# Regrouping the token tiles for the final layer norm and output store after the mixture of experts

A Trainium2 kernel in raw Bass, reviewed for correctness before it was run.

## The reference

~~~python
import numpy as np
import jax
import jax.numpy as jnp
def _softmax(x, axis=-1):
    return jax.nn.softmax(x, axis=axis)
def _gelu(x):
    return jax.nn.gelu(x, approximate=True)
def _silu(x):
    return jax.nn.silu(x)
def _sigmoid(x):
    return jax.nn.sigmoid(x)
def _layernorm(x, axis=-1, eps=1e-05):
    m = jnp.mean(x, axis=axis, keepdims=True)
    v = jnp.var(x, axis=axis, keepdims=True)
    return (x - m) / jnp.sqrt(v + eps)
def _scatter_add(tgt, idx, src, axis=0):
    return tgt.at[idx].add(src)
def _segment_sum(src, seg, n):
    return jax.ops.segment_sum(src, seg, n)
kernel_name = 'mk_decoder_postln_d1_seqx_r2_ef28ba'
def setup_inputs(seed: int=0):
    np.random.seed(seed)
    _w = jnp.asarray
    def _rec_inputs():
        import jax
        import jax.numpy as jnp
        _rk = jax.random.key(seed)
        x = -0.0002928 + 1 * jax.random.normal(jax.random.fold_in(_rk, 1), (8, 224, 512), jnp.float32)
        _lenS = 224 - jax.random.randint(jax.random.fold_in(_rk, 7), (8,), 0, max(1, 224 // 4) + 1, jnp.int32)
        _lenS2 = 750 - jax.random.randint(jax.random.fold_in(_rk, 8), (8,), 0, max(1, 750 // 4) + 1, jnp.int32)
        _ctx_1024P = jax.random.normal(jax.random.fold_in(_rk, 11), (8, 16, 512), jnp.float32)
        _ctx_1024c = jax.random.dirichlet(jax.random.fold_in(_rk, 511), 0.3 * jnp.ones((16,), jnp.float32), (8, 750))
        _ctx_1024t = jnp.einsum('bsk,bkd->bsd', _ctx_1024c, _ctx_1024P)
        _ctx_1024t = _ctx_1024t * jax.lax.rsqrt(jnp.mean(jnp.square(_ctx_1024t)) + 1e-12) * 0.953939
        ctx_1024 = -1.39393e-06 + 0.999914 * (_ctx_1024t + 0.3 * jax.random.normal(jax.random.fold_in(_rk, 611), (8, 750, 512), jnp.float32))
        _validS = jnp.arange(224)[None, :] < _lenS[:, None]
        _validS2 = jnp.arange(750)[None, :] < _lenS2[:, None]
        _causal = jnp.tril(jnp.ones((224, 224), dtype=bool))
        mask_BxSxS2_bf0 = jnp.logical_not(jnp.ones((8, 224, 750), dtype=bool))
        return (x, ctx_1024, mask_BxSxS2_bf0)
    x, ctx_1024, mask_BxSxS2_bf0 = _rec_inputs()
    def _L0_attn_setup():
        import jax, jax.numpy as jnp
        import numpy as np
        import math
        D_MODEL = 512
        NUM_HEADS = 16
        B, L = (2, 1024)
        PERIODS = (1.0, 30.0)
        WEIGHTS = (0.8, 0.4)
        SIGMAS = (0.5, 2.0)
        def _gaussian_mask(length):
            idx = jnp.arange(length, dtype=jnp.float32)
            delta = jnp.abs(idx[:, None] - idx[None, :])
            mask = jnp.zeros_like(delta)
            for p, w, sigma in zip(PERIODS, WEIGHTS, SIGMAS):
                if p < 0.2:
                    continue
                mask = mask + w * jnp.exp(-(delta - p) ** 2 / (2.0 * sigma ** 2))
            return mask
        key = jax.random.key(seed)
        ks = jax.random.split(key, 10)
        s = 1.0 / math.sqrt(D_MODEL)
        inp = {'x': jax.random.normal(ks[0], (B, L, D_MODEL), dtype=jnp.float32), 'Wq': jax.random.normal(ks[1], (D_MODEL, D_MODEL), dtype=jnp.float32) * s, 'bq': jax.random.normal(ks[2], (D_MODEL,), dtype=jnp.float32) * 0.01, 'Wk': jax.random.normal(ks[3], (D_MODEL, D_MODEL), dtype=jnp.float32) * s, 'bk': jax.random.normal(ks[4], (D_MODEL,), dtype=jnp.float32) * 0.01, 'Wv': jax.random.normal(ks[5], (D_MODEL, D_MODEL), dtype=jnp.float32) * s, 'bv': jax.random.normal(ks[6], (D_MODEL,), dtype=jnp.float32) * 0.01, 'Wo': jax.random.normal(ks[7], (D_MODEL, D_MODEL), dtype=jnp.float32) * s, 'bo': jax.random.normal(ks[8], (D_MODEL,), dtype=jnp.float32) * 0.01, 'prior_lambda': jnp.asarray(2.0, dtype=jnp.float32)}
        return inp
    _L0_attn_all = _L0_attn_setup()
    _L0_attn_in = {k: v for k, v in _L0_attn_all.items() if k in ('Wq', 'bq', 'Wk', 'bk', 'Wv', 'bv', 'Wo', 'bo', 'prior_lambda')}
    del _L0_attn_all
    def _L0_xattn_setup():
        import jax, jax.numpy as jnp
        import numpy as np
        NUM_HEADS = 16
        NEG_INF = float('-inf')
        key = jax.random.key(seed)
        ks = jax.random.split(key, 8)
        B, S, D = (2, 1024, 512)
        return {'query': jax.random.normal(ks[0], (B, S, D), jnp.float32), 'key': jax.random.normal(ks[1], (B, S, D), jnp.float32), 'value': jax.random.normal(ks[2], (B, S, D), jnp.float32), 'attention_mask': jnp.zeros((B, S, S), dtype=bool), 'Wq': jax.random.normal(ks[3], (D, D), jnp.float32) * D ** (-0.5), 'Wk': jax.random.normal(ks[4], (D, D), jnp.float32) * D ** (-0.5), 'Wv': jax.random.normal(ks[5], (D, D), jnp.float32) * D ** (-0.5), 'Wout': jax.random.normal(ks[6], (D, D), jnp.float32) * D ** (-0.5), 'b_out': jnp.zeros((D,), jnp.float32), 'is_causal': 1}
    _L0_xattn_all = _L0_xattn_setup()
    _L0_xattn_in = {k: v for k, v in _L0_xattn_all.items() if k in ('Wq', 'Wk', 'Wv', 'Wout', 'b_out')}
    del _L0_xattn_all
    def _L0_ffn_setup():
        import jax, jax.numpy as jnp
        import numpy as np
        D_MODEL = 512
        NUM_EXPERTS = 8
        TOP_K = 2
        key = jax.random.key(seed)
        ks = jax.random.split(key, 5)
        scale = 1.0 / np.sqrt(D_MODEL)
        x = jax.random.normal(ks[0], (4, 1024, D_MODEL), dtype=jnp.float32)
        We = jax.random.uniform(ks[1], (NUM_EXPERTS, D_MODEL, D_MODEL), jnp.float32, -scale, scale)
        be = jax.random.uniform(ks[2], (NUM_EXPERTS, D_MODEL), jnp.float32, -scale, scale)
        Wg = jax.random.uniform(ks[3], (NUM_EXPERTS, D_MODEL), jnp.float32, -scale, scale)
        bg = jax.random.uniform(ks[4], (NUM_EXPERTS,), jnp.float32, -scale, scale)
        return {'x': x, 'We': We, 'be': be, 'Wg': Wg, 'bg': bg}
    _L0_ffn_all = _L0_ffn_setup()
    _L0_ffn_in = {k: v for k, v in _L0_ffn_all.items() if k in ('We', 'be', 'Wg', 'bg')}
    del _L0_ffn_all
    return {'x': x, 'ctx_1024': ctx_1024, 'mask_BxSxS2_bf0': mask_BxSxS2_bf0, 'L0_attn_Wq': _L0_attn_in['Wq'], 'L0_attn_bq': _L0_attn_in['bq'], 'L0_attn_Wk': _L0_attn_in['Wk'], 'L0_attn_bk': _L0_attn_in['bk'], 'L0_attn_Wv': _L0_attn_in['Wv'], 'L0_attn_bv': _L0_attn_in['bv'], 'L0_attn_Wo': _L0_attn_in['Wo'], 'L0_attn_bo': _L0_attn_in['bo'], 'L0_attn_prior_lambda': _L0_attn_in['prior_lambda'], 'L0_xattn_Wq': _L0_xattn_in['Wq'], 'L0_xattn_Wk': _L0_xattn_in['Wk'], 'L0_xattn_Wv': _L0_xattn_in['Wv'], 'L0_xattn_Wout': _L0_xattn_in['Wout'], 'L0_xattn_b_out': _L0_xattn_in['b_out'], 'L0_ffn_We': _L0_ffn_in['We'], 'L0_ffn_be': _L0_ffn_in['be'], 'L0_ffn_Wg': _L0_ffn_in['Wg'], 'L0_ffn_bg': _L0_ffn_in['bg']}
def reference(x, ctx_1024, mask_BxSxS2_bf0, L0_attn_Wq, L0_attn_bq, L0_attn_Wk, L0_attn_bk, L0_attn_Wv, L0_attn_bv, L0_attn_Wo, L0_attn_bo, L0_attn_prior_lambda, L0_xattn_Wq, L0_xattn_Wk, L0_xattn_Wv, L0_xattn_Wout, L0_xattn_b_out, L0_ffn_We, L0_ffn_be, L0_ffn_Wg, L0_ffn_bg):
    import jax
    import jax.numpy as jnp
    def _L0_attn_ref(x, Wq, bq, Wk, bk, Wv, bv, Wo, bo, prior_lambda):
        import jax, jax.numpy as jnp
        import numpy as np
        import math
        D_MODEL = 512
        NUM_HEADS = 16
        B, L = (2, 1024)
        PERIODS = (1.0, 30.0)
        WEIGHTS = (0.8, 0.4)
        SIGMAS = (0.5, 2.0)
        def _gaussian_mask(length):
            idx = jnp.arange(length, dtype=jnp.float32)
            delta = jnp.abs(idx[:, None] - idx[None, :])
            mask = jnp.zeros_like(delta)
            for p, w, sigma in zip(PERIODS, WEIGHTS, SIGMAS):
                if p < 0.2:
                    continue
                mask = mask + w * jnp.exp(-(delta - p) ** 2 / (2.0 * sigma ** 2))
            return mask
        Bx, Lx, D = x.shape
        H = NUM_HEADS
        hd = D // H
        def split_heads(t):
            return t.reshape(Bx, Lx, H, hd).transpose(0, 2, 1, 3)
        Q = split_heads(x @ Wq.T + bq)
        K = split_heads(x @ Wk.T + bk)
        V = split_heads(x @ Wv.T + bv)
        scores = jnp.einsum('bhqd,bhkd->bhqk', Q, K) / math.sqrt(hd)
        scores = scores + prior_lambda * _gaussian_mask(Lx)[None, None, :, :]
        attn = jax.nn.softmax(scores, axis=-1)
        out = jnp.einsum('bhqk,bhkd->bhqd', attn, V)
        out = out.transpose(0, 2, 1, 3).reshape(Bx, Lx, D)
        return out @ Wo.T + bo
    def _L0_xattn_ref(query, key, value, attention_mask, Wq, Wk, Wv, Wout, b_out, is_causal):
        import jax, jax.numpy as jnp
        import numpy as np
        NUM_HEADS = 16
        NEG_INF = float('-inf')
        B, q_len, D = query.shape
        k_len = key.shape[1]
        H = NUM_HEADS
        dk = D // H
        q = (query @ Wq.T).reshape(B, q_len, H, dk).transpose(0, 2, 1, 3)
        k = (key @ Wk.T).reshape(B, k_len, H, dk).transpose(0, 2, 1, 3)
        v = (value @ Wv.T).reshape(B, k_len, H, dk).transpose(0, 2, 1, 3)
        scores = jnp.einsum('bhqd,bhkd->bhqk', q, k) / jnp.sqrt(jnp.float32(dk))
        if is_causal:
            causal = jnp.triu(jnp.ones((q_len, k_len), dtype=bool), k=1)
            scores = jnp.where(causal, NEG_INF, scores)
        scores = jnp.where(attention_mask[:, None, :, :], NEG_INF, scores)
        attn = jax.nn.softmax(scores, axis=-1)
        attn = jnp.where(jnp.isnan(attn), 0.0, attn)
        out = jnp.einsum('bhqk,bhkd->bhqd', attn, v)
        out = out.transpose(0, 2, 1, 3).reshape(B, q_len, D)
        return out @ Wout.T + b_out
    def _L0_ffn_ref(x, We, be, Wg, bg):
        import jax, jax.numpy as jnp
        import numpy as np
        D_MODEL = 512
        NUM_EXPERTS = 8
        TOP_K = 2
        B, S, D = x.shape
        xf = x.reshape(-1, D)
        gate_logits = xf @ Wg.T + bg
        topk_vals, topk_idx = jax.lax.top_k(gate_logits, TOP_K)
        gate_w = jax.nn.softmax(topk_vals, axis=-1)
        all_out = jnp.einsum('nd,ehd->neh', xf, We) + be
        sel = jnp.take_along_axis(all_out, topk_idx[:, :, None], axis=1)
        out = jnp.sum(sel * gate_w[:, :, None], axis=1)
        return out.reshape(B, S, D)
    x = _layernorm(x + _L0_attn_ref(x, L0_attn_Wq, L0_attn_bq, L0_attn_Wk, L0_attn_bk, L0_attn_Wv, L0_attn_bv, L0_attn_Wo, L0_attn_bo, L0_attn_prior_lambda), axis=-1)
    x = _layernorm(x + _L0_xattn_ref(x, ctx_1024, ctx_1024, mask_BxSxS2_bf0, L0_xattn_Wq, L0_xattn_Wk, L0_xattn_Wv, L0_xattn_Wout, L0_xattn_b_out, 1), axis=-1)
    x = _layernorm(x + _L0_ffn_ref(x, L0_ffn_We, L0_ffn_be, L0_ffn_Wg, L0_ffn_bg), axis=-1)
    return x
_drawn_inputs = setup_inputs
def setup_inputs(seed=0):
    import zlib
    import numpy as np
    out = dict(_drawn_inputs(seed))
    spreads = {'L0_xattn_b_out': (0.0, 0.1)}
    factors = {'L0_attn_bq': 3.749, 'L0_attn_bk': 8.0, 'L0_ffn_be': 3.354}
    for name, (base, spread) in spreads.items():
        noise = np.random.default_rng([zlib.crc32(name.encode()), seed]).standard_normal(out[name].shape)
        drawn = base * np.exp(spread * noise) if base else spread * noise
        out[name] = jnp.asarray(drawn.astype(out[name].dtype))
    for name, factor in factors.items():
        out[name] = (out[name] * factor).astype(out[name].dtype)
    return out
~~~

## The kernel before

This version passed the check below.

Parts that the change does not touch are left out, as marked.

~~~python
from contextlib import ExitStack
import concourse.bass as bass
from concourse import mybir
F32 = mybir.dt.float32
F32R = mybir.dt.float32r
I32 = mybir.dt.int32
U32 = mybir.dt.uint32
U8 = mybir.dt.uint8
BF16 = mybir.dt.bfloat16
ALU = mybir.AluOpType
ACT = mybir.ActivationFunctionType
B, S, D = 8, 224, 512
H, HD = 16, 32
NE, TOP = 8, 8
P = 128
KC = D // P
HC = P // HD
T = 112
NT = S // T
STEPS = 2 * B
TOKENS = B * S
MT = TOKENS // P
ST = 2 * TOKENS // P + NE - 1
EARLY = 8
GROUPS = ((0, EARLY), (EARLY, MT))
FOURS = ((0, 4), (4, 8), (8, 12), (12, 14))
LOADS = ((0, 4), (4, 8), (8, 10), (10, 12), (12, 14))
ROOT = float(HD) ** 0.5
SCALE = 1.0 / ROOT
EPS = 1e-5
MASKED = -1.0e30
LOWEST = -3.0e38
RSQRT_MAGIC = float(0x5F3759DF)
LT, LC, LV = 3, 4, 5
DRAIN = H + LV
P_RING = 4
TURN_SLOTS = {"self": {("x", 0): 0, ("x", 1): 1},
              "cross": {("c", 0): 0, ("c", 1): 1, ("x", 0): 1, ("x", 1): 2}}
OUT_SLOTS = (2, 5)
ATT_SLOT = (3, 5)
STACK_DMAS = 12
LN_OPS = 15
SELF_SLOT = {"k": 1, "q": 0, "v": 2, "o": 3}
CROSS_SLOT = {"k": 4, "q": 0, "v": 5, "o": 1}
EXPERT = 6
# ... lines 46 to 52 left out
JOBS = weight_jobs()
JOBS_AT = {}
# ... lines 55 to 115 left out
def decoder_layer(nc, a, out):
    with ExitStack() as ctx:
        def sb(name, shape, dt=F32, stack=ctx):
            return stack.enter_context(nc.sbuf_tensor(name, shape, dt))
        def sem(name):
            return ctx.enter_context(nc.semaphore(name))
        x1_dram = nc.dram_tensor("x1_rows", (B, S, D), F32).ap()
        x2_dram = nc.dram_tensor("x2_rows", (B, S, D), F32).ap()
        sorted_dram = nc.dram_tensor("sorted_rows", (ST * P, D), F32).ap()
        products_dram = nc.dram_tensor("product_rows", (ST * P, D), F32).ap()
# ... lines 126 to 221 left out
        def bank(name):
            return ctx.enter_context(nc.psum_tensor(name, [P, 512], F32))
# ... lines 224 to 297 left out
        FILLS = (("k", 0), ("q", 0), ("k", 1), ("q", 1))
        PLANE = {"q": 0, "k": 2}
# ... lines 300 to 695 left out
                if n == 0:
                    fill_done(dve, i - 1, kind, "p", 3, False)
                for what, f in leaves_at(end, n - 1):
                    if (what, f) != ("p", 3):
                        fill_done(dve, i, nxt, what, f, False)
                if before and n == ATT_SLOT[0] + 1:
                    attended_split(dve, i - 1, before, 0, False)
                if before and n == ATT_SLOT[1] + 1:
                    attended_split(dve, i - 1, before, 1, False)
                for (what, f), slot in end.items():
                    if slot == n - 1 and what in ("o", "O") and f >= 2:
                        dve_add_rows(dve, i - 2 if what == "o" else i - 1, f - 2)
                for what, step in (("o", i - 2), ("O", i - 1)):
                    if (what, 3) in end and (what == "O" or before2) and 2 <= n - end[(what, 3)] <= 6:
                        at = n - end[(what, 3)] - 1
                        for k in range((at - 1) * 3, at * 3):
                            dve_ln_op(dve, step, k)
                if not nxt and n == H - 1:
                    attended_split(dve, i, kind, 0, False)
                if not nxt and n == H + 2:
                    gate_logits(dve, 0)
            if not nxt:
                attended_split(dve, i, kind, 1, False)
        def pool_norm(pool, i, kind, n):
            r = n % P_RING
            pool.wait_ge(recip_ready, head(i, n))
            if cross(kind):
                for qt in range(NT):
                    w = key_tiles(kind, qt) * T
                    last = nc.gpsimd.tensor_tensor(probs[:, r, qt, 0:w], probs[:, r, qt, 0:w],
                                                   recip[:, r, qt:qt + 1].broadcast_to((T, w)), ALU.mult)
            else:
                last = nc.gpsimd.tensor_tensor(
                    probs[:, r], probs[:, r],
                    recip[:, r, :].rearrange("p (a b) -> p a b", b=1).broadcast_to((T, NT, S)), ALU.mult)
            last.then_inc(normed, 1)
        def pool_residual(pool, i, kind):
            pool.wait_ge(residual_in, i * 16 + 16)
            b = out_bias[:, 1 if cross(kind) else 0, :].rearrange("p (a b) -> p a b", a=1).broadcast_to((T, NT, D))
            nc.gpsimd.tensor_tensor(residual[:, :, :], residual[:, :, :], b, ALU.add).then_inc(residual_ready, 1)
        def pool_mask(pool, s):
            wait_alone(pool, (mask_in, (s - B) * 16 + 16), (biased, head(s - 1, 7)))
            nc.gpsimd.tensor_scalar(mask_bias[:, :, :], mask_u8[:, :, :], MASKED, None, ALU.mult).then_inc(bias_scaled, 1)
            wait_alone(pool, (bias_scaled, s - B + 1))
            nc.gpsimd.affine_select(out=mask_bias[:, :, :], in_=mask_bias[:, :, :], compare_op=ALU.is_ge,
                                    fill=MASKED, base=0, pattern=[[T, NT], [-1, S]],
                                    channel_multiplier=1).then_inc(bias_ready, 1)
        def pool_step(pool, i, kinds):
            before2, before, kind, nxt = kinds
            for n in range(H):
                pool_norm(pool, i, kind, n)
                for m in JOBS_AT.get((i, n), []) if isinstance(i, int) else []:
                    if JOBS[m][3] == "pool":
                        weight_lo(pool, m, "pool")
                if before and n == 8:
                    pool_residual(pool, i - 1, before)
                if nxt and cross(nxt) and n == 10:
                    pool_mask(pool, i + 1)
        def load_matrix(sp, name):
            for matrix, c, slot, _ in JOBS:
                if matrix == name:
                    sp.dma_start(raw_weights[slot][:, 1, c, :], a[name][:, c, :]).then_inc(raw_in[slot][c], 16)
        def load_expert(sp, e):
            sp.dma_start(raw_experts[e][:, 1, :, :], a["experts"][e]).then_inc(expert_in[e], 16)
        def batch_rows(dram, b):
            return dram[b].rearrange("(t p) d -> p t d", p=T)
        def load_sources(sp, s, kind, first):
            if not first:
                sp.wait_ge(x_turned, s * 2)
            if cross(kind):
                sp.wait_ge(rows_stored, (s - B) * 16 + 16)
                sp.dma_start(nat_x[:, :, :], batch_rows(x1_dram, s - B)).then_inc(x_in, 16)
                if not (isinstance(s, int) and s == B):
                    sp.wait_ge(c_turned, (s - B) * 2)
                sp.dma_start(nat_c[:, :, :], a["context"][s - B, 0:S, :].rearrange("(t p) d -> p t d", p=T)).then_inc(c_in, 16)
            else:
                sp.dma_start(nat_x[:, :, :], batch_rows(a["x"], s)).then_inc(x_in, 16)
        def load_residual(sp, i, kind):
            if not (isinstance(i, int) and i == 0):
                sp.wait_ge(rows_added, i * 2)
            src = batch_rows(x1_dram, i - B) if cross(kind) else batch_rows(a["x"], i)
            sp.dma_start(residual[:, :, :], src).then_inc(residual_in, 16)
        def load_mask(sp, s):
            if not (isinstance(s, int) and s == B):
                wait_alone(sp, (bias_scaled, s - B))
            sp.dma_start(mask_u8[:, :, :], a["mask"][s - B, 0:S, 0:S].rearrange("(t p) k -> p t k", p=T)).then_inc(mask_in, 16)
        def stack_unit(sp, s, unit):
            wait_alone(sp, (qk_lo, s * 4 + 2 * unit + 2))
            if unit == 1 or not (isinstance(s, int) and s == 0):
                if not (isinstance(s, int) and s == 0):
                    sp.wait_ge(scored, s * H - (0 if unit else 8))
            for j in range(HC):
                for role, planes in enumerate((slice(0, 3, 2), slice(1, 3), slice(0, 4, 3))):
                    sp.dma_start(stacks[unit][HD * role:HD * role + HD, j, :, :].bitcast(F32),
                                 qk[HD * j:HD * j + HD, planes, :].bitcast(F32)).then_inc(stacked[unit], 16)
        def store_rows(sp, i, kind):
            sp.wait_ge(rows_normed, i + 1)
            dst = batch_rows(x2_dram, i - B) if cross(kind) else batch_rows(x1_dram, i)
            sp.dma_start(dst, rows[:, :, :]).then_inc(rows_stored, 16)
        def place_values(sp, s, unit):
            used = [] if isinstance(s, int) and s == 0 else [(pv_done, head(s - 1, 8 * unit + 7))]
            wait_alone(sp, (v_copied, s * 2 + 2), *used)
            at = slice(unit * D // 2, (unit + 1) * D // 2)
            sp.dma_start(values[:, :, at], values_next[:, :, at]).then_inc(v_placed[unit], 16)
        def double_bias(sp, i):
            wait_alone(sp, (bias_ready, i - B + 1), (biased, i * H))
            sp.dma_start(late_bias[:, :, :], mask_bias[:, :, :]).then_inc(bias_doubled, 16)
        def load_weights(sp, i):
            if i == 0:
                load_matrix(sp, "cross_k")
                load_matrix(sp, "cross_v")
            if i == B - 1:
                sp.wait_ge(qk_full, 4 * B)
                load_matrix(sp, "cross_q")
                load_matrix(sp, "cross_o")
            if i == STEPS - 2:
                sp.wait_ge(v_full, 2 * B)
                load_expert(sp, 0)
                sp.wait_ge(o_full, 2 * B)
                load_expert(sp, 1)
        def sp_step(sp, i, kinds, nxt2):
            before2, before, kind, nxt = kinds
            if isinstance(i, int) and i == B - 1:
                load_weights(sp, i)
            stack_unit(sp, i, 1)
            if cross(kind):
                double_bias(sp, i)
            if isinstance(i, int) and i != B - 1:
                load_weights(sp, i)
            if nxt2:
                load_sources(sp, i + 2, nxt2, False)
            place_values(sp, i, 1)
            if kind == "self" and before:
                rows = ST * P // (B - 1)
                sp.dma_start(sorted_dram[bass.ds((i - 1) * rows, rows), :], a["x"].rearrange("b s d -> (b s) d")[0:rows, :]
                             ).then_inc(filler_in, 16)
            if nxt and cross(nxt):
                load_mask(sp, i + 1)
            if before:
                load_residual(sp, i - 1, before)
            if nxt:
                stack_unit(sp, i + 1, 0)
            if before2:
                store_rows(sp, i - 2, before2)
            if nxt:
                place_values(sp, i + 1, 0)
            else:
                load_tiles(sp, 2)
            if isinstance(i, int) and i == STEPS - 2:
                sp.wait_ge(v_full, 2 * STEPS)
                sp.wait_ge(qk_full, 4 * STEPS - 1)
                load_tiles(sp, 0)
                load_tiles(sp, 1)
        def load_tiles(sp, n):
            lo, hi = LOADS[n]
            sp.wait_ge(rows_stored, 16 * (B + (hi * P + S - 1) // S))
            sp.dma_start(acc[:, lo:hi, :], x2_dram.rearrange("b s d -> (b s) d")[lo * P:hi * P, :].rearrange(
                "(t p) d -> p t d", p=P)).then_inc(acc_in[n], 16)
        def sp_experts(sp):
            load_residual(sp, STEPS - 1, "cross")
            store_rows(sp, STEPS - 2, "cross")
            load_tiles(sp, 3)
            first = TOKENS - S - 12 * P
            sp.dma_start(acc[0:first, 12, :], x2_dram[B - 2, S - first:S, :]).then_inc(acc_in[4], 16)
            sp.wait_ge(rows_normed, STEPS)
            for dst, src in ((acc[first:P, 12, :], rows[0:P - first, 0, :]), (acc[0:T - P + first, 13, :], rows[P - first:T, 0, :]),
                             (acc[T - P + first:P, 13, :], rows[:, 1, :])):
                sp.dma_start(dst, src).then_inc(acc_in[4], 16)
            sp.dma_start(tables_f[:, 0, :], a["before"]).then_inc(tables_in, 16)
            sp.dma_start(tables_f[:, 1, :], a["ones"]).then_inc(tables_in, 16)
            sp.dma_start(tile_iota[:, :], a["tile_iota"]).then_inc(tables_in, 16)
            for r in range(3):
                sp.dma_start(be_raw[r * NE:(r + 1) * NE, :], a["expert_bias"]).then_inc(be_in, 16)
            sp.wait_ge(o_full, 2 * STEPS)
            for e in range(2, 6):
                load_expert(sp, e)
            sp.wait_ge(logits_full, 4)
            for e in range(6, NE):
                load_expert(sp, e)
            sp.wait_ge(be_step, 3)
            sp.dma_start(be_stack[2 * NE:3 * NE, :].bitcast(F32), be_lo[0:NE, :].bitcast(F32)).then_inc(be_stacked, 16)
            for t in range(MT):
                sp.wait_ge(scattered[t], 32)
            sp.wait_ge(bias_full, MT)
            def load(j, s, wait=True):
                if wait:
                    sp.wait_ge(m_turned, MT + j - 1)
                sp.dma_start(rows_x[:, s, :], sorted_dram[bass.ds(j * P, P), :]).then_inc(rows_in[s], 16)
            load(0, 0, False)
            load(1, 1, False)
            with sp.Fori(1, ST // 2) as it:
                for s in range(2):
                    load(it * 2 + s, s)
            load(ST - 1, 0)
            for g, tiles in enumerate(M_GROUPS):
                sp.wait_ge(m_normed, g + 1)
                lo, hi = tiles
                sp.dma_start(out.rearrange("b s d -> (b s) d")[lo * P:hi * P, :].rearrange("(t p) d -> p t d", p=P),
                             acc[:, lo:hi, :]).then_inc(out_stored, 16)
            sp.wait_ge(out_stored, 16 * len(M_GROUPS))
        M_GROUPS = ((0, 4), (4, 8), (8, 12), (12, 14))
        M_LN = LN_OPS - 1
        LATE_JOBS = min(m for m, j in enumerate(JOBS) if j[0] == "e2")
        def tile_bank(t):
            return (proj_bank if t < EARLY else turn_bank)[t % 2]
        def pe_turn_tile(pe, t):
            for n, (lo, _) in enumerate(LOADS):
                if t == lo:
                    pe.wait_ge(acc_in[n], 64 if n == 4 else 16)
            if t < 2:
                pe.wait_ge(rows_added, 2 * (STEPS - 3) + t + 1)
            elif t in (EARLY, EARLY + 1):
                pe.wait_ge(*copies(STEPS - 1, H - 2 + t - EARLY))
            else:
                pe.wait_ge(m_lo, t - 1)
            for c in range(KC):
                last = nc.tensor.transpose(tile_bank(t)[:, c * P:c * P + P], acc[:, t, c * P:c * P + P], ident[:, :])
            last.then_inc(m_turned, 1)
        def pe_logits(pe, g):
            lo, hi = FOURS[g]
            pe.wait_ge(m_lo, hi)
            if g == 0:
                pe.wait_ge(gate_lo, 1)
            pe.wait_ge(rows_added, 2 * (STEPS - 2 if g < 2 else STEPS - 1) + g % 2 + 1)
            run(three_passes(proj_bank[g % 2][0:NE, 0:(hi - lo) * P], lambda hl, c: gate_w[:, hl, c, :],
                             lambda hl, c: x2t[:, lo % EARLY:lo % EARLY + hi - lo, hl, c, :])).then_inc(logits_full, 1)
        def pe_turn_logits(pe, group):
            pe.wait_ge(logits_copied, 2 * group + 2)
            lo, hi = GROUPS[group]
            for t in range(lo, hi):
                last = nc.tensor.transpose(proj_bank[0][:, (t - lo) * NE:(t - lo) * NE + NE],
                                           logits_t[:, t * P:t * P + P], ident[0:NE, 0:NE])
            last.then_inc(logits_turned, 1)
        def pe_last_output(pe, half):
            for h in (2 * half, 2 * half + 1):
                for m in range(6):
                    pe_output_piece(pe, STEPS - 1, "cross", h, m, (logits_added, 1 - h))
        def pe_experts(pe):
            pe_last_output(pe, 0)
            for t in (EARLY, EARLY + 1):
                pe_turn_tile(pe, t)
            pe_last_output(pe, 1)
            for t in range(*LOADS[3]):
                pe_turn_tile(pe, t)
            pe_logits(pe, 2)
            for t in range(*LOADS[4]):
                pe_turn_tile(pe, t)
            pe_logits(pe, 3)
            pe_turn_logits(pe, 1)
            pe.wait_ge(biased, head(STEPS - 1, H - 1))
            pe.wait_ge(chosen_ready, 2)
            cols = MT * NE
            nc.tensor.matmul(score_bank[0][:, 0:cols], before[:, :], chosen[:, :], start=True, stop=False)
            for t in range(1, MT):
                nc.tensor.matmul(score_bank[0][:, t * NE:cols], ones[:, :], chosen[:, 0:cols - t * NE],
                                 start=False, stop=t == MT - 1)
            for t in range(MT):
                last = nc.tensor.matmul(score_bank[0][:, cols:cols + NE], ones[:, :], chosen[:, t * NE:t * NE + NE],
                                        start=t == 0, stop=t == MT - 1)
            last.then_inc(ranked, 1)
            pe.wait_ge(gates_done, 2)
            for f, (lo, hi) in enumerate(FOURS):
                if f >= 2:
                    pe.wait_ge(gates_copied, f - 1)
                for t in range(lo, hi):
                    last = nc.tensor.transpose(turn_bank[f % 2][0:3 * NE, (t - lo) * P:(t - lo) * P + P],
                                               gate_hl[:, t, :].bitcast(F32), ident[:, :])
                last.then_inc(gates_turned, 1)
            pe.wait_ge(logits_added, 2)
            pe.wait_ge(gates_copied, 4)
            pe.wait_ge(be_stacked, 16)
            for t in range(MT):
                if t >= 2:
                    pe.wait_ge(bias_added, t - 1)
                nc.tensor.matmul(proj_bank[t % 2][:, :], gates_t[:, t * P:t * P + P], be_stack[:, :],
                                 start=True, stop=True).then_inc(bias_full, 1)
            pe.wait_ge(bias_added, MT)
            pe.wait_ge(w_lo["dve"], lo_count(len(JOBS) - 1, "dve"))
            pe.wait_ge(w_lo["pool"], lo_count(len(JOBS) - 1, "pool"))
            pe.wait_ge(ends_ready, 1)
            def turn(j, s):
                pe.wait_ge(rows_in[s], j * 8 + (16 - 8 * s))
                pe.wait_ge(m_lo, MT + j - 1)
                for c in range(KC):
                    last = nc.tensor.transpose(turn_bank[s][:, c * P:c * P + P], rows_x[:, s, c * P:c * P + P], ident[:, :])
                last.then_inc(m_turned, 1)
            def product(j, s):
                e = pe.value_load(expert_of[0:1, bass.ds(j, 1)], min_val=0, max_val=NE - 1)
                pe.wait_ge(m_lo, MT + j + 1)
                if not isinstance(j, int) or j >= 2:
                    pe.wait_ge(y_copied, j - 1)
                run(three_passes(proj_bank[s][:, :], lambda hl, c: xt[:, s, hl, c, :],
                                 lambda hl, c: experts[:, bass.ds(e, 1), hl, c, :])).then_inc(product_full, 1)
            turn(0, 0)
            for j in range(2):
                turn(j + 1, 1 - j)
                product(j, j)
            with pe.Fori(1, ST // 2) as it:
                for s in range(2):
                    turn(it * 2 + s + 1, 1 - s)
                    product(it * 2 + s, s)
            product(ST - 1, 0)
        def tile_split(eng, t, is_act):
            ps = tile_bank(t)[:, :].rearrange("p (c n) -> p c n", c=KC)
            if is_act:
                if t == 0:
                    eng.wait_ge(stacked[1], 16 * STACK_DMAS * STEPS)
                eng.wait_ge(m_turned, t + 1)
                nc.scalar.activation(x2t[:, t % EARLY, 0, :, :], ps, ACT.Copy).then_inc(m_hi, 1)
            else:
                eng.wait_ge(m_hi, t + 1)
                nc.vector.tensor_tensor(x2t[:, t % EARLY, 1, :, :], ps, x2t[:, t % EARLY, 0, :, :], ALU.subtract).then_inc(m_lo, 1)
        def act_logits(act, g):
            lo, hi = FOURS[g]
            act.wait_ge(logits_full, g + 1)
            nc.scalar.activation(logits_t[:, lo * P:hi * P], proj_bank[g % 2][0:NE, 0:(hi - lo) * P],
                                 ACT.Copy).then_inc(logits_copied, 1)
        def act_pair_exp(act, group):
            lo, hi = GROUPS[group]
            act.wait_ge(pair_diff, group + 1)
            nc.scalar.activation(pair_w[:, 1, lo:hi], pair_w[:, 0, lo:hi], ACT.Exp).then_inc(pair_exp, 1)
        def act_experts(act):
            for t in range(EARLY, 12):
                tile_split(act, t, True)
            act_norm_rows(act, STEPS - 1)
            act_logits(act, 2)
            act_pair_exp(act, 0)
            for t in range(12, MT):
                tile_split(act, t, True)
            act_logits(act, 3)
            for m in range(LATE_JOBS, LATE_JOBS + 8):
                act_weight_hi(act, m)
            act_pair_exp(act, 1)
            for f, (lo, hi) in enumerate(FOURS):
                act.wait_ge(gates_turned, f + 1)
                nc.scalar.activation(gates_t[:, lo * P:hi * P], turn_bank[f % 2][0:3 * NE, 0:(hi - lo) * P],
                                     ACT.Copy).then_inc(gates_copied, 1)
            for m in range(LATE_JOBS + 8, len(JOBS)):
                act_weight_hi(act, m)
            def hi(j, s):
                act.wait_ge(m_turned, MT + j + 1)
                if not isinstance(j, int) or j >= 2:
                    act.wait_ge(product_full, j - 1)
                nc.scalar.activation(xt[:, s, 0, :, :], turn_bank[s][:, :].rearrange("p (c n) -> p c n", c=KC),
                                     ACT.Copy).then_inc(m_hi, 1)
            def copy(j, s):
                act.wait_ge(product_full, j + 1)
                if not isinstance(j, int) or j >= 2:
                    act.wait_ge(y_stored[s], j * 8 - 8 * s)
                nc.scalar.activation(y_out[:, s, :], proj_bank[s][:, :], ACT.Copy).then_inc(y_copied, 1)
                act.wait_ge(y_copied, j + 1)
                act.dma_start(products_dram[bass.ds(j * P, P), :], y_out[:, s, :]).then_inc(y_stored[s], 16)
            hi(0, 0)
            for j in range(2):
                hi(j + 1, 1 - j)
                copy(j, j)
            with act.Fori(1, ST // 2) as it:
                for s in range(2):
                    hi(it * 2 + s + 1, 1 - s)
                    copy(it * 2 + s, s)
            copy(ST - 1, 0)
            for g, (lo, hi) in enumerate(M_GROUPS):
                act.wait_ge(m_ln, (g + 1) * M_LN)
                for t in range(lo, hi):
                    last = nc.scalar.activation(acc[:, t, :], acc[:, t, :], ACT.Identity,
                                                bias=m_shift[:, t:t + 1], scale=m_rstd[:, t:t + 1])
                last.then_inc(m_normed, 1)
        def pool_experts(pool):
            pool.wait_ge(filler_in, 16 * (B - 1))
            pool.wait_ge(placed, 1)
            for n in range(len(LOADS)):
                pool.wait_ge(acc_in[n], 64 if n == 4 else 16)
            for t in range(MT):
                for k in range(2):
                    at = k * MT + t
                    nc.gpsimd.indirect_dma_start(sorted_dram[:, :], bass.IndirectOffsetOnAxis(ap=place[:, at:at + 1], axis=0),
                                                 acc[:, t, :], None).then_inc(scattered[t], 16)
            pool.wait_ge(product_full, ST)
            for s in range(2):
                pool.wait_ge(y_stored[s], 16 * ((ST + 1 - s) // 2))
            for t in range(MT):
                for k in range(2):
                    at = k * MT + t
                    nc.gpsimd.indirect_dma_start(gathered[:, t, k, :], None, products_dram[:, :],
                                                 bass.IndirectOffsetOnAxis(ap=place[:, at:at + 1], axis=0)).then_inc(gathered_in[t], 16)
        def gate_logits(dve, group):
            lo, hi = GROUPS[group]
            dve.wait_ge(logits_turned, group + 1)
            nc.vector.tensor_tensor(
                logits[:, lo:hi, :], proj_bank[0][:, 0:(hi - lo) * NE].rearrange("p (t e) -> p t e", e=NE),
                gate_bias[:, :].rearrange("p (a e) -> p a e", a=1).broadcast_to((P, hi - lo, NE)),
                ALU.add).then_inc(logits_added, 1)
        def dve_experts(dve):
            links = [0]
            def link(instruction):
                links[0] += 1
                instruction.then_inc(gate_step, 1)
                dve.wait_ge(gate_step, links[0])
            def spread(x, tiles):
                return x.rearrange("p (a b) -> p a b", b=1).broadcast_to((P, tiles.stop - tiles.start, NE))
            def gate_first(g):
# ... lines 1097 to 1222 left out
            for t0 in range(0, MT, 2):
# ... lines 1224 to 1233 left out
                for t in (t0, t0 + 1):
                    dve.wait_ge(added, 2 * t0 + 3 + t - t0)
                    nc.vector.bn_stats(m_stats[:, t, :], acc[:, t, :]).then_inc(m_measured, 1)
                    some_links(2)
                for lo, hi in M_GROUPS:
                    if t0 + 2 == hi:
                        some_links(len(chain))
# ... lines 1241 to 1338 left out
def kernel(**inputs):
# ... lines 1340 to 1364 left out
    for name, value in arrays.items():
        value = np.ascontiguousarray(value)
        named[f"in_{name}"] = value
        aps[name] = nc.dram_tensor(f"in_{name}", value.shape, mybir.dt.from_np(value.dtype), kind="ExternalInput").ap()
    out = nc.dram_tensor("out_rows", (B, S, D), F32, kind="ExternalOutput").ap()
# ... lines 1370 to 1373 left out
~~~

## The change

The last layer norm handles the 14 token tiles in groups: VectorE computes scale and shift for a group, ScalarE applies them, and SP stores the group's rows. The change replaces four groups of 4, 4, 4 and 2 tiles with three groups of 6, 5 and 3. That means one fewer chain of small dependent VectorE operations and one fewer output DMA, while a short last group keeps the tail after the final tile small. The waits on ScalarE and SP take their counts from `M_GROUPS`, so they follow the new partition.

~~~diff
--- before.py
+++ after.py
@@ -892,9 +892,9 @@
                 lo, hi = tiles
                 sp.dma_start(out.rearrange("b s d -> (b s) d")[lo * P:hi * P, :].rearrange("(t p) d -> p t d", p=P),
                              acc[:, lo:hi, :]).then_inc(out_stored, 16)
             sp.wait_ge(out_stored, 16 * len(M_GROUPS))
-        M_GROUPS = ((0, 4), (4, 8), (8, 12), (12, 14))
+        M_GROUPS = ((0, 6), (6, 11), (11, 14))
         M_LN = LN_OPS - 1
         LATE_JOBS = min(m for m, j in enumerate(JOBS) if j[0] == "e2")
         def tile_bank(t):
             return (proj_bank if t < EARLY else turn_bank)[t % 2]
~~~

## The check

The check is the build for the chip, then a run in the instruction-level simulator with its race detector on. The run must end, and the outputs must be finite and agree with the reference within bounds. The ways it can end:

A. it passes
B. a data race: two accesses to the same memory (SBUF, PSUM or DRAM) that nothing orders, a PSUM bank conflict among them
C. a semaphore race: a wait that different increments can meet, or an increment or clear that is not ordered with a wait and can change what the wait sees
D. deadlock or hang: instructions wait on each other for ever, whether the build finds the cycle, the simulator stops, or the run times out
E. NaN or inf turns up in an output or on the way
F. wrong values: finite, but they differ from the reference by more than the check allows
G. a read of memory that was never written or still holds another tile's data, or an access out of bounds
H. the build refuses the kernel: no space, an operand or instruction that the hardware rules do not allow, or a check of the builder such as low-precision accumulation
I. the chip stops the program with an error

## The review, before the run

Only `M_GROUPS` changes. Its visible users are the store loop in `sp_experts`, the normalising loop in `act_experts`, and the chain scheduling in `dve_experts`.

**Coverage.** (0,6), (6,11), (11,14) cover tiles 0 to 13 once, with no gap or overlap. The slices of `acc`, `m_shift` and `m_rstd` stay within 14 tiles.

**SP.** It waits `m_normed` for 1, 2, 3, issues three DMAs, and then waits `out_stored` for 16 * 3 = 48. The counts follow the tuple. Each store reads a disjoint part of `acc` after ScalarE's increment for that group. This is safe if ScalarE gets through all three groups.

**ScalarE.** `act.wait_ge(m_ln, (g + 1) * M_LN)` with `M_LN = LN_OPS - 1` = 14 asks for 14, 28 and 42. VectorE must therefore run three full chains of 14 increments.

**VectorE, the doubtful place.** The loop is `for t0 in range(0, MT, 2)`. A group is picked up only where `if t0 + 2 == hi:` holds.
- `t0 + 2` takes the values 2, 4, 6, 8, 10, 12, 14.
- Before the change, `hi` was 4, 8, 12, 14. All are even, so four chains ran and `m_ln` reached 56, as ScalarE required.
- Now `hi` is 6, 11, 14. Six matches at `t0 = 4` and fourteen at `t0 = 12`. Eleven is odd and never matches.
- The chain for (6,11) is therefore never scheduled. Tiles 6 to 10 still get their `bn_stats`, but nothing turns those into scale and shift.
- Two chains give at most 2 * 14 = 28 increments of `m_ln`. ScalarE's third wait needs 42 and cannot be met.
- SP then waits for ever on `m_normed` at 3, and its final wait for 48 is never reached.

**What comes before that wait.** The chain body is not shown, so there are two cases.
- If its own waits use the group's index, the (11,14) chain expects `m_ln` at 28 or more while it stands at 14. VectorE itself stops, and ScalarE stops at its second wait.
- If they use a running counter, the (11,14) chain lifts `m_ln` to 28. That wrongly releases ScalarE for group 1.
- ScalarE would then read `m_shift[:, 6:11]` and `m_rstd[:, 6:11]`, which no chain wrote. In untouched memory these are NaN, and a finiteness check might stop the run there. In reused memory the values are stale.
- In either case, if nothing stops the run earlier, ScalarE hangs at 42. This is the unsatisfiable semaphore wait that the Trainium skill, "Debugging Trainium Hangs", lists first among kernel-level causes.

**Other items checked.**
- The waits on `added` and the `m_measured` increments depend on `t0` and `t`, not on groups.
- `some_links(2)` only paces a chain. `some_links(len(chain))` drains the old chain before the next starts, so longer gaps between groups do no harm.
- A six-tile group is wider than the old maximum of four. Scratch sized for four tiles would overflow, but `m_shift` and `m_rstd` are indexed by absolute tile, so their MT width suggests the scratch follows suit.
- No PSUM bank, matmul or dtype is touched. The expert loops finish their work as before.
- No new pair of unordered accesses appears: ScalarE rewrites `acc` only after an `m_ln` wait, and SP reads it only after `m_normed`.

The place that deserves least trust is `if t0 + 2 == hi:` against the odd boundary 11. A partition of tiles visited in pairs needs even boundaries, or a test that accepts the first pair reaching `hi`.

Chances: A 2%, B 2%, C 1%, D 66%, E 14%, F 2%, G 11%, H 2%, I 0%.

Forecast: D

## The result

The version read memory that it had not written, or went out of bounds.

~~~text
RuntimeError: Attempt to read data for sbuf tensor m_shift (id: 103) accessed memory that's uninitialized
~~~

## The repair

A later version passed the same check. Against the failing version:

~~~diff
--- before.py
+++ after.py
@@ -887,19 +887,19 @@
                 for s in range(2):
                     load(it * 2 + s, s)
             load(ST - 1, 0)
             for g, tiles in enumerate(M_GROUPS):
                 sp.wait_ge(m_normed, g + 1)
                 lo, hi = tiles
                 sp.dma_start(out.rearrange("b s d -> (b s) d")[lo * P:hi * P, :].rearrange("(t p) d -> p t d", p=P),
                              acc[:, lo:hi, :]).then_inc(out_stored, 16)
             sp.wait_ge(out_stored, 16 * len(M_GROUPS))
-        M_GROUPS = ((0, 6), (6, 11), (11, 14))
+        M_GROUPS = ((0, 6), (6, 10), (10, 14))
         M_LN = LN_OPS - 1
         LATE_JOBS = min(m for m, j in enumerate(JOBS) if j[0] == "e2")
         def tile_bank(t):
             return (proj_bank if t < EARLY else turn_bank)[t % 2]
         def pe_turn_tile(pe, t):
             for n, (lo, _) in enumerate(LOADS):
                 if t == lo:
                     pe.wait_ge(acc_in[n], 64 if n == 4 else 16)
             if t < 2:
~~~

## Why

**The fault.** The new tuple is `M_GROUPS = ((0, 6), (6, 11), (11, 14))`. VectorE walks the tiles in pairs, `for t0 in range(0, MT, 2)`, and takes up a group only at `if t0 + 2 == hi:`. With `MT` = 14, the sum `t0 + 2` is 2, 4, 6, 8, 10, 12 and 14. The bound 6 is met at `t0` = 4 and the bound 14 at `t0` = 12. The bound 11 is odd and is never met. No chain of layer-norm operations is set up for tiles 6 to 10, so their columns of `m_shift` and `m_rstd` get no values.

**How the message comes about.** ScalarE iterates over all three groups, because its loop is `for g, (lo, hi) in enumerate(M_GROUPS)`. For each it waits `act.wait_ge(m_ln, (g + 1) * M_LN)`, with `M_LN` = 15 - 1 = 14.

1. The chain for (0, 6) brings `m_ln` to 14. ScalarE's first wait is met, and it reads columns 0 to 5, which that chain wrote.
2. The next chain to run is the one for (11, 14). Its increments carry `m_ln` on to 28.
3. ScalarE's second wait asks for 28 and is met, although the increments came from another group's chain.
4. ScalarE then issues the activation with `bias=m_shift[:, t:t + 1], scale=m_rstd[:, t:t + 1]` for `t` from 6. Nothing has written that column, and the simulator refuses the read: "sbuf tensor m_shift (id: 103) accessed memory that's uninitialized".

The semaphore counts finished operations and does not name the group that finished. ScalarE takes a count of 28 to mean that groups 0 and 1 are ready, but here it means that groups 0 and 2 are.

In ScalarE's program order this read comes before the wait for 42. Two chains give only 28 increments, so that third wait could never have been met, and SP's wait for `m_normed` at 3 and its final wait for `out_stored` at 48 could not have been met either. The run stopped before ScalarE got that far.

**The repair.** One line changes, to `((0, 6), (6, 10), (10, 14))`. The bounds 6, 10 and 14 are met at `t0` = 4, 8 and 12. Three chains run, every tile's shift and scale are written, and `m_ln` reaches 42. The waits for 14, 28 and 42 again correspond to groups 0, 1 and 2 in order. This removes the cause, and it does not merely silence the check. The later version passed.

The first group keeps its six tiles in the repair, so the wider group is not the fault. The number of groups stays at three, so the SP loop and its final wait for 48 have no part in it.

**What the evidence does not settle.** The body of the chain is left out above. That the second chain raised `m_ln` to 28 is inferred: tiles 0 to 5 have their chain, so the unwritten columns that ScalarE can meet first belong to its second group. The message gives neither an engine nor a column. Whether the failing version would hang at 42 with the check for uninitialised reads off is not run.

## On a chip

By the code, and with the chain's increments inferred as above, a run on a chip would go wrong too: ScalarE would normalise tiles 6 to 10 with whatever `m_shift` and `m_rstd` held, and would then wait for `m_ln` at 42 when only 28 increments come. An unsatisfiable semaphore wait is the first kernel-level cause of a hang in the Trainium skill's "Debugging Trainium Hangs". No run on a chip is shown.

## The review in hindsight

The review named the cause exactly: "Eleven is odd and never matches." It also described the path that the message points to, where the last chain "wrongly releases ScalarE for group 1" and ScalarE reads columns that no chain wrote. It still chose D.

The step that went wrong is the weighing. The sentence "if nothing stops the run earlier, ScalarE hangs at 42" is conditional and holds on the running-counter path, though with waits by group index ScalarE would stop at 28. The forecast rested on that hang and set aside the question asked, which is what fails first. On the running-counter path ScalarE's program order settles it: the activations of the second group come before the wait for 42, so a read of never-written memory precedes the hang.

The review also handled that read as NaN that "a finiteness check might stop", and gave E more than G. Letter G names a read of memory never written, which fits this access directly.

Whether VectorE's own waits would stop it first depended on lines left out above, so some chance for D was fair. The visible `link` helper, with `links[0] += 1`, shows the running-counter style in the same function and gave that path some support.

## What to carry to other kernels

When a table of ranges is changed, find every loop that reads it and check how each recognises a boundary. A loop that steps by two from zero and tests for equality skips an odd bound silently, while a loop that enumerates the table does not.

A counting semaphore shared by several groups says how many operations finished, not which ones. If one group is skipped, the next group's increments can release a consumer early. Walk the consumer in program order to see whether it meets unwritten data before it meets the wait that can never be satisfied.
